# A change to a kernel

A Trainium2 kernel in Tile for eight cores. Each change is traced through the code before it is run; then its result is given, and at the end why.

## The inputs

From the reference program:

~~~python
kernel_name = 'mk_flamingo_gated_d1_seqx_r4_cf50c5'
~~~

The reference program's inputs, by name, type and shape, before any split over the cores:

~~~text
x: bfloat16 [8, 256, 512]
ctx_2048: bfloat16 [8, 256, 512]
g_xattn: bfloat16 [1]
g_ffn: bfloat16 [1]
L0_xattn_Wq: bfloat16 [512, 512]
L0_xattn_Wk: bfloat16 [128, 512]
L0_xattn_Wv: bfloat16 [128, 512]
L0_xattn_Wfc: bfloat16 [512, 512]
L0_xattn_bfc: bfloat16 [512]
L0_ffn_router_weight: bfloat16 [8, 512]
L0_ffn_sh_gate: bfloat16 [2048, 512]
L0_ffn_sh_up: bfloat16 [2048, 512]
L0_ffn_sh_down: bfloat16 [512, 2048]
L0_ffn_r_gate: bfloat16 [256, 512]
L0_ffn_r_up: bfloat16 [256, 512]
L0_ffn_r_down: bfloat16 [512, 256]
~~~

## The kernel

This version passes the check below.

~~~python
from concourse import mybir
from concourse.masks import make_identity
from concourse.replica_groups import get_cc_xor_peer_info
BF = mybir.dt.bfloat16
F32 = mybir.dt.float32
I32 = mybir.dt.int32
AF = mybir.ActivationFunctionType
OP = mybir.AluOpType
AX = mybir.AxisListType
ALL = ("core_a", "core_b", "hbm")
SHIFT, OFF = 0.28, (-64.0, 60.0)
PAD = 12
S_LO, S_HI = 1e-32, 1e34
def input_shard_spec():
    return {
        "x": (ALL, None, None),
        "ctx_2048": (ALL, None, None),
        "L0_xattn_Wfc": (ALL, None),
        "L0_ffn_sh_gate": (ALL, None),
        "L0_ffn_sh_up": (ALL, None),
        "L0_ffn_sh_down": (None, ALL),
        "L0_ffn_r_gate": (ALL, None),
        "L0_ffn_r_up": (ALL, None),
        "L0_ffn_r_down": (ALL, None),
    }
def kernel(tc, ins, outs):
    nc = tc.nc
    out = outs[0]
    from contextlib import ExitStack
    PE, ACT, DVE, POOL = mybir.EngineType.PE, mybir.EngineType.Activation, mybir.EngineType.DVE, mybir.EngineType.Pool
    with ExitStack() as ctx:
        cst = ctx.enter_context(tc.sbuf_pool(name="cst", bufs=1))
        wk = ctx.enter_context(tc.sbuf_pool(name="wk", bufs=2))
        ps = ctx.enter_context(tc.psum_pool(name="ps", bufs=1))
        def T(shape, dt, name):
            return cst.tile(shape, dt, name=name)
        def bank(tag, shape, dt=F32, bufs=1):
            return ps.tile(list(shape), dt, name=tag, tag=tag, bufs=bufs)
        SC = lambda shape=(128, 2, 512), dt=F32: bank("sc", shape, dt, bufs=2)
        GU = lambda shape=(128, 512), dt=F32: bank("gu", shape, dt, bufs=2)
        M = lambda shape=(128, 512), dt=F32: bank("m", shape, dt)
        DN = lambda shape=(128, 512), dt=F32: bank("dn", shape, dt)
        cs = lambda c: slice(c * 128, (c + 1) * 128)
        ctx.enter_context(tc.manual_schedule(engines={PE, ACT, DVE, POOL}))
        x_sb = T([128, 2, 512], BF, "x_sb")
        ctx_sb = T([128, 2, 512], BF, "ctx_sb")
        wk_sb = T([128, 512], BF, "wk_sb")
        wv_sb = T([128, 512], BF, "wv_sb")
        wq_sb = T([128, 4, 512], BF, "wq_sb")
        fc_sb = T([64, 512], BF, "fc_sb")
        g_sb = T([128, 2, 512], BF, "g_sb")
        u_sb = T([128, 2, 512], BF, "u_sb")
        d_sb = T([128, 4, 256], BF, "d_sb")
        rg_sb = T([32, 512], BF, "rg_sb")
        ru_sb = T([32, 512], BF, "ru_sb")
        rd_sb = T([64, 256], BF, "rd_sb")
        rt_sb = T([8, 512], BF, "rt_sb")
        bfc_sb = T([128, 512], BF, "bfc_sb")
        gx_sb = T([128, 2], BF, "gx_sb")
        xv = ins["x"][0].rearrange("(t p) d -> p t d", p=128)
        wqv = ins["L0_xattn_Wq"].rearrange("(b p) d -> p b d", p=128)
        gv = ins["L0_ffn_sh_gate"].rearrange("(b p) d -> p b d", p=128)
        uv = ins["L0_ffn_sh_up"].rearrange("(b p) d -> p b d", p=128)
        sp, aq = nc.sync.dma_start, nc.scalar.dma_start
        sp(out=x_sb[:, 0], in_=xv[:, 0])
        aq(out=wq_sb[:, 0:2], in_=wqv[:, 0:2])
        sp(out=wk_sb[:], in_=ins["L0_xattn_Wk"][:, :])
        aq(out=ctx_sb[:], in_=ins["ctx_2048"][0].rearrange("(t p) d -> p t d", p=128))
        sp(out=x_sb[:, 1], in_=xv[:, 1])
        sp(out=fc_sb[:], in_=ins["L0_xattn_Wfc"][:, :])
        sp(out=rg_sb[:], in_=ins["L0_ffn_r_gate"][:, :])
        sp(out=ru_sb[:], in_=ins["L0_ffn_r_up"][:, :])
        sp(out=g_sb[:, 0], in_=gv[:, 0])
        sp(out=u_sb[:, 0], in_=uv[:, 0])
        sp(out=wq_sb[:, 2:4], in_=wqv[:, 2:4])
        sp(out=wv_sb[:], in_=ins["L0_xattn_Wv"][:, :])
        sp(out=gx_sb[:, 0:1], in_=ins["g_xattn"][:].partition_broadcast(128))
        sp(out=gx_sb[:, 1:2], in_=ins["g_ffn"][:].partition_broadcast(128))
        sp(out=g_sb[:, 1], in_=gv[:, 1])
        sp(out=u_sb[:, 1], in_=uv[:, 1])
        sp(out=d_sb[:], in_=ins["L0_ffn_sh_down"].rearrange("(b p) d -> p b d", p=128))
        sp(out=rd_sb[:], in_=ins["L0_ffn_r_down"][:, :])
        sp(out=rt_sb[:], in_=ins["L0_ffn_router_weight"][:, :])
        sp(out=bfc_sb[:], in_=ins["L0_xattn_bfc"][:].partition_broadcast(128))
        wz = T([128, 512], BF, "wz")
        nc.vector.memset(wz[:].bitcast(F32), 0.0)
        mhalf = T([128, 1], F32, "mhalf")
        nc.vector.memset(mhalf[:], -0.5)
        warm = T([128, 1], F32, "warm")
        nc.scalar.activation(warm[:], mhalf[:], AF.Exp)
        ones = T([128, 128], BF, "ones")
        nc.gpsimd.memset(ones[:], 1.0)
        ident = T([128, 128], BF, "ident")
        make_identity(nc, ident[:])
        va = T([128, 2, 8, 17], BF, "va")
        nc.gpsimd.memset(va[:], 1.0)
        par = T([128, 2], F32, "par")
        for r in range(2):
            nc.vector.tensor_reduce(par[:, r:r + 1], ident[:].rearrange("p (j e) -> p j e", e=32)[:, :, 16 * r:16 * r + 16], axis=AX.XY, op=OP.add)
        qm, km = T([128, 1], BF, "qm"), T([128, 1], BF, "km")
        for m_, o in zip((qm, km), OFF):
            nc.vector.memset(m_[64:65, :], o)
        wqT = T([128, 4, 4, 128], BF, "wqT")
        wkT = T([128, 4, 128], BF, "wkT")
        wvT = T([128, 4, 128], BF, "wvT")
        V, A, G = nc.vector.tensor_copy, nc.scalar.copy, nc.gpsimd.tensor_copy
        def ln_stats(src, tagp):
            st = wk.tile([128, 6], F32, name=tagp + "st")
            nc.vector.bn_stats(st[:], src)
            return ln_rest(st, tagp)
        def ln_rest(st, tagp):
            mv = wk.tile([128, 2], F32, name=tagp + "mv")
            nc.vector.bn_aggr(mv[:], st[:])
            ve = wk.tile([128, 1], F32, name=tagp + "ve")
            nc.vector.tensor_scalar(ve[:], mv[:, 1:2], 1e-5, None, op0=OP.add)
            rs = wk.tile([128, 1], F32, name=tagp + "rs")
            nc.gpsimd.tensor_tensor(rs[:], ve[:], mhalf[:], op=OP.pow)
            return mv, rs
        def ln_apply(dst, src, mv, rs):
            nc.vector.tensor_scalar(dst, src, mv[:, 0:1], rs[:], op0=OP.subtract, op1=OP.mult)
        ctxT = T([128, 4, 256], BF, "ctxT")
        xn = T([128, 2, 512], BF, "xn")
        xnT = T([128, 2, 4, 128], BF, "xnT")
        kT = T([128, 2, 256], BF, "kT")
        qT = T([128, 2, 512], BF, "qT")
        def wq_T(b, pt):
            for c in range(4):
                nc.tensor.transpose(pt[:, c, :], wq_sb[:, b, cs(c)], ident[:])
        def wq_cp(b, pt, cp):
            cp(wqT[:, :, :, 32 * b:32 * b + 32].rearrange("p c h (g d) -> p c g h d", d=16),
               pt[:].rearrange("p c (g h d) -> p c g h d", g=2, d=16))
        def T4(pt, src, cols=4):
            for c in range(cols):
                nc.tensor.transpose(pt[:, c, :], src[:, cs(c)], ident[:])
        LO, HI, FULL = slice(0, 64), slice(64, 128), slice(0, 128)
        def q_mm(t, rr, pq, hhs=range(4)):
            for hh in hhs:
                for c in range(4):
                    nc.tensor.matmul(pq[rr, cs(hh % (pq.shape[1] // 128))], wqT[:, c, hh, rr], xnT[:, t, c, :], start=(c == 0), stop=(c == 3))
        def q_cp(t, rr, pq, cp, c=slice(0, 512)):
            cp(qT[rr, t, c], pq[rr, c] if pq.shape[1] == 512 else pq[rr, :])
        def k_mm(pk, kt):
            for c in range(4):
                nc.tensor.matmul(pk[:, cs(kt)], wkT[:, c, :], ctxT[:, c, cs(kt)], start=(c == 0), stop=(c == 3))
        def k_cp(pk, r, kt):
            nc.vector.tensor_scalar(kT[:, r, cs(kt)], pk[:, cs(kt)], par[:, r:r + 1], None, op0=OP.mult)
        def heat(tile_, n):
            for _ in range(n):
                nc.tensor.matmul(tile_, ones[:], wz[:, 0:tile_.shape[-1]], start=True, stop=True)
        P = [T([128, 2, 2, 2, 4, 128], BF, f"P{s}") for s in range(2)]
        at = [T([128, 512], BF, f"at{t}") for t in range(2)]
        aT = [T([128, 4, 128], BF, f"aT{t}") for t in range(2)]
        den = T([128, 4, 16], F32, "den")
        def p2_tile(t, s, k, mT=None):
            kt, r2 = k // 2, k % 2
            sc = SC()
            for i in range(2):
                r = slice(64 * s + 32 * i, 64 * s + 32 * i + 32)
                nc.tensor.matmul(sc[:, i, :], kT[r, r2, cs(kt)], qT[r, t, :], start=True, stop=(mT is None))
                if mT is not None:
                    nc.tensor.matmul(sc[:, i, :], mT[0][r, r2, :], mT[1][r], start=False, stop=True)
            nc.scalar.activation(P[s][:, kt, r2].rearrange("p i h q -> p (i h q)"), sc[:].rearrange("p i n -> p (i n)"), AF.Exp,
                                 scale=0.25, bias=cb[:] if mT is None else 0.0)
        def quad(t, k):
            kt, r2 = k // 2, k % 2
            sc = [SC(), SC()]
            for s in range(2):
                for i in range(2):
                    r = slice(64 * s + 32 * i, 64 * s + 32 * i + 32)
                    nc.tensor.matmul(sc[s][:, i, :], kT[r, r2, cs(kt)], qT[r, t, :], start=True, stop=True)
            for s in range(2):
                nc.scalar.activation(P[s][:, kt, r2].rearrange("p i h q -> p (i h q)"), sc[s][:].rearrange("p i n -> p (i n)"), AF.Exp, scale=0.25, bias=cb[:])
        def av(t, s, pool=None):
            po = (pool or M)([128, 16, 17])
            for kt, r2 in ((0, 0), (0, 1), (1, 0), (1, 1)):
                for i in range(2):
                    for hh in range(4):
                        j = 2 * i + r2
                        nc.tensor.matmul(po[:, 4 * j + hh, :], P[s][:, kt, r2, i, hh, :], va[:, kt, 4 * s + j, :],
                                         start=(kt == 0 and j == 0 and hh == 0), stop=(kt == 1 and j == 3 and hh == 3))
            rc = den[:, 2 * t + s, :].rearrange("p (h o) -> p h o", o=1)
            nc.vector.reciprocal(rc, po[:, :, 16:17])
            nc.vector.tensor_tensor(at[t][:, s * 256:(s + 1) * 256].rearrange("p (h d) -> p h d", d=16),
                                    po[:, :, 0:16], rc.broadcast_to([128, 16, 16]), op=OP.mult)
        def at_T(t, s, pool, cp):
            pa = pool([128, 2, 128], BF)
            T4(pa, at[t][:, s * 256:(s + 1) * 256], 2)
            cp(aT[t][:, 2 * s:2 * s + 2, :], pa[:])
        pA = T([128, 512], BF, "pA")
        pB = T([128, 1024], BF, "pB")
        pC = T([128, 1024], BF, "pC")
        pD = T([128, 1152], BF, "pD")
        aA = T([128, 8, 512], BF, "aA")
        aB = T([128, 8, 1024], BF, "aB")
        aC = T([128, 8, 1024], BF, "aC")
        aD = T([128, 8, 1152], BF, "aD")
        rtT = T([128, 4, 8], BF, "rtT")
        def tr(groups, cps, pool=None):
            pt = (pool or GU)([128, sum(n * len(srcs) for _, srcs, n in groups)], BF)
            o = 0
            for _, srcs, n in groups:
                for sap in srcs:
                    nc.tensor.transpose(pt[:, o:o + n], sap, ident[0:n, 0:n])
                    o += n
            o = 0
            for (dst, srcs, n), cp in zip(groups, cps):
                if cp is not None:
                    cp(dst, pt[:, o:o + n * len(srcs)])
                o += n * len(srcs)
        def send(a, p):
            with tc.collective(replica_groups=[list(range(8))], shared_outs=[a[:]], sems=1) as cc:
                inc = cc.remote_dma_broadcast_einops(a[:], p[:], remote_sem=cc.sems[0], repeat="R p f -> S p R f")
                cc.wait_inc(cc.sems[0], inc, acquire=[a[:]])
        bufs = [(aA, pA), (aB, pB), (aC, pC), (aD, pD)]
        wide = ExitStack()
        cc = wide.enter_context(tc.collective(replica_groups=[list(range(8))], shared_outs=[a[:] for a, _ in bufs], sems=len(bufs)))
        def put(i):
            a, p = bufs[i]
            inc = cc.remote_dma_broadcast_einops(a[:], p[:], remote_sem=cc.sems[i], repeat="R p f -> S p R f")
            assert inc == 16
        def take(i):
            cc.wait_inc(cc.sems[i], 16, acquire=[bufs[i][0][:]])
        C4 = lambda t_: [t_[:, cs(c)] for c in range(4)]
        cv = lambda a, o, c, n: a[:, :, o:o + c * n].rearrange("p r (c n) -> p r c n", c=c)
        fcw = cv(aA, 0, 4, 64)
        rgw, ruw = cv(aA, 256, 4, 32), cv(aA, 384, 4, 32)
        gw = [cv(aB, 0, 4, 128), cv(aC, 0, 4, 128)]
        uw = [cv(aB, 512, 4, 128), cv(aC, 512, 4, 128)]
        dw = aD[:, :, 0:1024]
        rdw = cv(aD, 1024, 2, 64)
        rgp = T([128, 2, 4, 128], BF, "rgp")
        rup = T([128, 2, 4, 128], BF, "rup")
        x1 = T([128, 2, 512], F32, "x1")
        xn2T = T([128, 2, 4, 128], BF, "xn2T")
        tg = T([128, 2], F32, "tg")
        tgh = T([128, 1], F32, "tgh")
        bt = T([128, 512], F32, "bt")
        xb = T([128, 2, 512], F32, "xb")
        def fc_mm(t, s, pf):
            for h in range(2):
                for c in (2 * s, 2 * s + 1):
                    nc.tensor.matmul(pf[h][:], aT[t][:, c, :], fcw[:, 4 * h:4 * h + 4, c, :], start=(c == 0), stop=(c == 3))
        def chain1(t, pf):
            st = wk.tile([128, 2, 6], F32, name="l2st")
            hc = [slice(256 * h, 256 * h + 256) for h in range(2)]
            for h in range(2):
                nc.vector.scalar_tensor_tensor(x1[:, t, hc[h]], pf[h][:].rearrange("p r n -> p (r n)"), tg[:, 0:1], xb[:, t, hc[h]], op0=OP.mult, op1=OP.add)
            for h in range(2):
                nc.vector.bn_stats(st[:, h, :], x1[:, t, hc[h]])
            return ln_rest(st, "l2")
        def chain2(t, ln, mid=None):
            mv, rs = ln
            xc = wk.tile([128, 512], BF, name="xc")
            nc.vector.tensor_scalar(xc[:], x1[:, t, :], mv[:, 0:1], None, op0=OP.subtract)
            if mid is not None:
                mid()
            xn2 = wk.tile([128, 512], BF, name="xn2")
            nc.vector.tensor_scalar(xn2[:], xc[:], rs[:], None, op0=OP.mult)
            return xn2
        def chain3(t, xn2, pool, cp=V):
            pa = pool([128, 4, 128], BF)
            T4(pa, xn2)
            cp(xn2T[:, t], pa[:])
        ys = [T([128, 8, 512], BF, f"ys{t}") for t in range(2)]
        CUTS = [(0, 256), (256, 384), (384, 512)]
        yh = [T([128, 8, 256], BF, f"yh{i}") for i in range(2)]
        hs = [[T([128, 2, 128], BF, f"h{t}{k}") for k in range(9)] for t in range(2)]
        cw = [T([128, 1], F32, f"cw{t}") for t in range(2)]
        rhs = lambda t, c: xn2T[:, t, c, :]
        def router(t):
            pl = M([128, 8])
            for c in range(4):
                nc.tensor.matmul(pl[:], rhs(t, c), rtT[:, c, :], start=(c == 0), stop=(c == 3))
            top = wk.tile([128, 8], F32, name="top")
            nc.vector.max(top[:], pl[:])
            nt = wk.tile([128, 1], F32, name="nt")
            nc.vector.tensor_scalar(nt[:], top[:, 0:1], -1.0, None, op0=OP.mult)
            e2 = wk.tile([128, 2], F32, name="e2")
            sm = wk.tile([128, 1], F32, name="sm")
            nc.scalar.activation(e2[:], top[:, 0:2], AF.Exp, bias=nt[:], accum_out=sm[:])
            def rest():
                rs = wk.tile([128, 1], F32, name="rsm")
                nc.vector.reciprocal(rs[:], sm[:])
                w2 = wk.tile([128, 2], F32, name="w2")
                nc.vector.tensor_scalar(w2[:], e2[:], rs[:], None, op0=OP.mult)
                nc.vector.tensor_reduce(cw[t][:], w2[:], axis=AX.X, op=OP.add)
                nc.vector.tensor_tensor(cw[t][:], cw[t][:], tgh[:], op=OP.mult)
            return rest
        def gu(t, k, pg, mid=None, early=False):
            if k == 0:
                ws = [lambda c, w=w, q=q: w[:, q, c, :] for w in (rgp, rup) for q in range(2)]
            else:
                b, rp = (k - 1) // 4, (k - 1) % 4
                ws = [lambda c, w=w[b], r=2 * rp + i: w[:, r, c, :] for w in (gw, uw) for i in range(2)]
            th = wk.tile([128, 2, 128], F32, name="th", bufs=3)
            for n, w in enumerate(ws):
                if n == 2:
                    if early:
                        nc.scalar.activation(th[:], pg[:, 0:2, :], AF.Tanh, scale=0.5)
                    if mid is not None:
                        mid()
                for c in range(4):
                    nc.tensor.matmul(pg[:, n, :], w(c), rhs(t, c), start=(c == 0), stop=(c == 3))
            if not early:
                nc.scalar.activation(th[:], pg[:, 0:2, :], AF.Tanh, scale=0.5)
            return th, pg
        def gu2(t, k, st):
            th, pg = st
            a = wk.tile([128, 2, 128], F32, name="sa", bufs=3)
            nc.vector.scalar_tensor_tensor(a[:], th[:], 1.0, pg[:, 0:2, :], op0=OP.add, op1=OP.mult)
            nc.vector.tensor_tensor(hs[t][k][:], a[:], pg[:, 2:4, :], op=OP.mult)
        x1r = [T([128, 512], F32, f"x1r{t}") for t in range(2)]
        def dn_r(t, pd):
            for q in range(2):
                nc.tensor.matmul(pd[:], hs[t][0][:, q, :], rdw[:, :, q, :], start=(q == 0), stop=(q == 1))
        def dn_e(t, pd):
            nc.vector.scalar_tensor_tensor(x1r[t][:], pd[:].rearrange("p r n -> p (r n)"), cw[t][:], x1[:, t, :], op0=OP.mult, op1=OP.add)
        def dn_s(t, k, pd):
            b, rp = (k - 1) // 4, (k - 1) % 4
            for i in range(2):
                nc.tensor.matmul(pd[:], hs[t][k][:, i, :], dw[:, 2 * rp + i, b * 512:(b + 1) * 512],
                                 start=(k == 1 and i == 0), stop=(k == 8 and i == 1))
        def dn_h(k, cut, pd):
            b, rp = (k - 1) // 4, (k - 1) % 4
            for i in range(2):
                nc.tensor.matmul(pd[:], hs[1][k][:, i, :], dw[:, 2 * rp + i, b * 512 + cut[0]:b * 512 + cut[1]],
                                 start=(k == 1 and i == 0), stop=(k == 8 and i == 1))
        def y_h(i, pd):
            b, e = CUTS[i]
            y = T([128, e - b], BF, f"yo{i}")
            nc.vector.scalar_tensor_tensor(y[:], pd[:], tgh[:], x1r[1][:, b:e], op0=OP.mult, op1=OP.add)
            return y
        def end_h(ysrc):
            n = len(CUTS)
            with tc.collective(replica_groups=[list(range(8))], shared_outs=[y[:] for y in yh], sems=n) as cc:
                for arm in tc.SwitchCoreId([POOL], n=128):
                    rank = arm.logical % 8
                    peer = get_cc_xor_peer_info(arm.logical, rank, node_id_4=arm.node_id_4)
                    for i, (b, e) in enumerate(CUTS):
                        o = b % 256
                        cc.remote_dma(yh[b // 256][:, rank, o:o + e - b], ysrc[i][:], remote_sem=cc.sems[i], pid=peer.peer_pid,
                                      routing_id=peer.peer_routing_id, dma_engine_mask=peer.peer_dma_mask)
                    if rank == 0:
                        inc = sum(bin(get_cc_xor_peer_info(arm.logical + r, r, node_id_4=arm.node_id_4).peer_dma_mask).count("1")
                                  for r in range(8))
                        for i, (b, e) in enumerate(CUTS):
                            cc.wait_inc(cc.sems[i], inc, acquire=[yh[b // 256][:]])
            for i in range(2):
                nc.sync.dma_start(out=out[:, 128:256, i * 256:(i + 1) * 256].rearrange("r p d -> p r d"), in_=yh[i][:])
        def end(t, pd):
            y = T([128, 512], BF, f"y{t}")
            nc.vector.scalar_tensor_tensor(y[:], pd[:], tgh[:], x1r[t][:], op0=OP.mult, op1=OP.add)
            send(ys[t], y)
            nc.sync.dma_start(out=out[:, t * 128:(t + 1) * 128, :].rearrange("r p d -> p r d"), in_=ys[t][:])
        G4 = (128, 4, 128)
        B4 = ([128, 4, 128], BF)
        hot = DN()
        heat(hot[:], 7)
        ln0 = ln_stats(x_sb[:, 0, :], "l1")
        q0, q1 = GU(*B4), GU(*B4)
        wq_T(0, q0)
        wq_T(1, q1)
        wq_cp(1, q1, A)
        ln_apply(xn[:, 0, :], x_sb[:, 0, :], *ln0)
        wq_cp(0, q0, V)
        px = M(*B4)
        T4(px, xn[:, 0, :])
        V(xnT[:, 0], px[:])
        pc = SC(*B4)
        T4(pc, ctx_sb[:, 0])
        A(ctxT[:, :, cs(0)], pc[:])
        pw = DN(*B4)
        T4(pw, wk_sb)
        V(wkT[:], pw[:])
        pc = SC(*B4)
        T4(pc, ctx_sb[:, 1])
        pqa, pqb = GU((128, 256)), M((128, 256))
        q_mm(0, LO, pqa, (0, 1))
        nc.vector.tensor_reduce(qm[LO, :], pqa[LO, :], axis=AX.X, op=OP.max, apply_absolute_value=True)
        q_cp(0, LO, pqa, A, slice(0, 256))
        pk = DN((128, 256))
        k_mm(pk, 0)
        nc.vector.tensor_reduce(km[LO, :], pk[LO, 0:128], axis=AX.X, op=OP.max, apply_absolute_value=True)
        k_cp(pk, 0, 0)
        q_mm(0, LO, pqb, (2, 3))
        q_cp(0, LO, pqb, A, slice(256, 512))
        A(ctxT[:, :, cs(1)], pc[:])
        pcb = SC((128, 1))
        nc.tensor.matmul(pcb[:], qm[0:65, :].broadcast_to([65, 128]), km[0:65, :], start=True, stop=True)
        cb = T([128, 1], F32, "cb")
        nc.vector.tensor_scalar(cb[:], pcb[:], -SHIFT / 16, 0.0, op0=OP.mult, op1=OP.min)
        k_cp(pk, 1, 0)
        q2, q3 = GU(*B4), GU(*B4)
        wq_T(2, q2)
        nc.scalar.activation(tg[:], gx_sb[:], AF.Tanh)
        p2_tile(0, 0, 0)
        wq_T(3, q3)
        wq_cp(2, q2, V)
        k_mm(pk, 1)
        p2_tile(0, 0, 1)
        wq_cp(3, q3, V)
        k_cp(pk, 0, 1)
        k_cp(pk, 1, 1)
        st1 = wk.tile([128, 6], F32, name="l1st")
        nc.vector.bn_stats(st1[:], x_sb[:, 1, :])
        pq = GU()
        q_mm(0, HI, pq, (0, 1))
        p2_tile(0, 0, 2)
        ln1 = ln_rest(st1, "l1")
        q_mm(0, HI, pq, (2, 3))
        q_cp(0, HI, pq, V)
        p2_tile(0, 0, 3)
        ln_apply(xn[:, 1, :], x_sb[:, 1, :], *ln1)
        ptA = M((128, 512), BF)
        tr([(pA[:, 0:256], C4(fc_sb), 64), (pA[:, 256:512], C4(rg_sb) + C4(ru_sb), 32)], [None, None], lambda *a: ptA)
        V(pA[:], ptA[:])
        put(0)
        nc.gpsimd.tensor_scalar(tgh[:], tg[:, 1:2], 0.5, None, op0=OP.mult)
        nc.gpsimd.tensor_scalar(bt[:], bfc_sb[:], tg[:, 0:1], None, op0=OP.mult)
        nc.gpsimd.tensor_tensor(xb[:, 0, :], x_sb[:, 0, :], bt[:], op=OP.add)
        p2_tile(0, 1, 0)
        pt = GU(*B4)
        T4(pt, wv_sb)
        V(wvT[:], pt[:])
        px = DN(*B4)
        T4(px, xn[:, 1, :])
        V(xnT[:, 1], px[:])
        p2_tile(0, 1, 1)
        pv = GU([128, 2, 128])
        for kt in range(2):
            for c in range(4):
                nc.tensor.matmul(pv[:, kt, :], ctxT[:, c, cs(kt)], wvT[:, c, :], start=(c == 0), stop=(c == 3))
        V(va[:, :, :, 0:16], pv[:].rearrange("p k (g d) -> p k g d", d=16))
        p2_tile(0, 1, 2)
        ptb = M([128, 1024], BF)
        tr([(pB[:], C4(g_sb[:, 0]) + C4(u_sb[:, 0]), 128)], [V], lambda *a: ptb)
        take(0)
        put(1)
        p2_tile(0, 1, 3)
        av(0, 0, DN)
        av(0, 1, GU)
        for q in range(2):
            nc.gpsimd.tensor_copy(rgp[:, q].rearrange("p c (r n) -> p r c n", r=4), rgw[:, 4 * q:4 * q + 4])
            nc.gpsimd.tensor_copy(rup[:, q].rearrange("p c (r n) -> p r c n", r=4), ruw[:, 4 * q:4 * q + 4])
        at_T(0, 0, M, A)
        pq = GU()
        q_mm(1, FULL, pq, (0, 1))
        q_cp(1, FULL, pq, A, slice(0, 256))
        pf0 = DN((128, 4, 64)), M((128, 4, 64))
        at_T(0, 1, GU, V)
        fc_mm(0, 0, pf0)
        fc_mm(0, 1, pf0)
        q_mm(1, FULL, pq, (2, 3))
        q_cp(1, FULL, pq, A, slice(256, 512))
        ln = chain1(0, pf0)
        ptc = GU([128, 1024], BF)
        tr([(pC[:], C4(g_sb[:, 1]) + C4(u_sb[:, 1]), 128)], [None], lambda *a: ptc)
        quad(1, 0)
        ptd = GU([128, 1024], BF)
        tr([(pD[:, 0:1024], [d_sb[:, o, cs(b)] for b in range(2) for o in range(4)], 128)], [None], lambda *a: ptd)
        pte = M([128, 160], BF)
        tr([(pD[:, 1024:1152], [rd_sb[:, cs(c)] for c in range(2)], 64), (rtT[:].rearrange("p c n -> p (c n)"), C4(rt_sb), 8)], [None, None], lambda *a: pte)
        xn2 = chain2(0, ln)
        V(pC[:], ptc[:])
        put(2)
        chain3(0, xn2, DN)
        quad(1, 1)
        V(pD[:, 0:1024], ptd[:])
        V(pD[:, 1024:1152], pte[:, 0:128])
        V(rtT[:].rearrange("p c n -> p (c n)"), pte[:, 128:160])
        put(3)
        nc.gpsimd.tensor_tensor(xb[:, 1, :], x_sb[:, 1, :], bt[:], op=OP.add)
        for y in yh:
            nc.gpsimd.memset(y[:].bitcast(F32), 0.0)
        take(1)
        take(2)
        s0 = gu(0, 0, GU(G4))
        rest0 = router(0)
        s1 = gu(0, 1, GU(G4), lambda: quad(1, 2))
        gu2(0, 0, s0)
        rest0()
        s0 = gu(0, 2, M(G4))
        gu2(0, 1, s1)
        s1 = gu(0, 3, DN(G4), lambda: quad(1, 3))
        gu2(0, 2, s0)
        s0 = gu(0, 4, GU(G4))
        gu2(0, 3, s1)
        s1 = gu(0, 5, GU(G4), lambda: (av(1, 0), av(1, 1, SC)), True)
        gu2(0, 4, s0)
        at_T(1, 0, M, A)
        s0 = gu(0, 6, SC(G4), lambda: at_T(1, 1, SC, A))
        gu2(0, 5, s1)
        mm = T([128, 2], F32, "mm")
        nc.vector.tensor_reduce(mm[:, 0:1], den[:], axis=AX.XY, op=OP.max)
        nc.vector.tensor_reduce(mm[:, 1:2], den[:], axis=AX.XY, op=OP.min)
        pf1 = M((128, 4, 64)), DN((128, 4, 64))
        fc_mm(1, 0, pf1)
        fc_mm(1, 1, pf1)
        s1 = gu(0, 7, SC(G4))
        ln = chain1(1, pf1)
        b0 = T([128, 1], F32, "b0")
        bad = T([128, 1], BF, "bad")
        flag = T([1, 1], I32, "flag")
        def verdict():
            nc.vector.tensor_scalar(b0[:], mm[:, 0:1], 1.0 / S_LO, None, op0=OP.is_gt)
            nc.vector.scalar_tensor_tensor(bad[:], mm[:, 1:2], 1.0 / S_HI, b0[:], op0=OP.is_lt, op1=OP.add)
        xn2 = chain2(1, ln, verdict)
        take(3)
        wide.close()
        s2 = gu(0, 8, GU(G4))
        pd0 = DN()
        dn_s(0, 1, pd0)
        pb = GU([1, 1])
        nc.tensor.matmul(pb[:], bad[:], ones[:, 0:1], start=True, stop=True)
        V(flag[:], pb[:])
        chain3(1, xn2, M, A)
        pr = GU((128, 8, 64))
        dn_r(0, pr)
        gu2(0, 6, s0)
        gu2(0, 7, s1)
        gu2(0, 8, s2)
        dn_e(0, pr)
        s0 = gu(1, 1, SC(G4))
        gu2(1, 1, s0)
        fv = nc.values_load(flag[0:1, 0:1], min_val=0, max_val=256)
        s0 = gu(1, 2, SC(G4))
        gu2(1, 2, s0)
        for k in range(2, 9):
            dn_s(0, k, pd0)
        with tc.If(fv > 0):
            Mp = T([128, 4, 128], BF, "Mp")
            nc.vector.memset(Mp[:].bitcast(F32), 0.0)
            mTs = T([128, 4, 128], BF, "mTs")
            on = T([128, 2, 128], BF, "on")
            for r2 in range(2):
                sel = wk.tile([128, 1], F32, name="sel")
                nc.vector.tensor_reduce(sel[:], ident[:].rearrange("p (j e) -> p j e", e=32)[:, :, 2 * r2:2 * r2 + 2], axis=AX.XY, op=OP.add)
                nc.vector.tensor_scalar(on[:, r2, :], ones[:], sel[:], None, op0=OP.mult)
            for t in range(2):
                for s in range(2):
                    for i in range(2):
                        for r2 in range(2):
                            r = slice(64 * s + 32 * i, 64 * s + 32 * i + 32)
                            o = 64 * s + 32 * i + 2 * r2
                            sc = SC((128, 4, 256))
                            for hh in range(4):
                                nc.tensor.matmul(sc[:, hh, :], qT[r, t, cs(hh)], kT[r, r2, :], start=True, stop=True)
                            mx = wk.tile([128, 4], F32, name="mx")
                            nc.vector.tensor_reduce(mx[:], sc[:], axis=AX.X, op=OP.max, negate=True)
                            V(Mp[:, :, o], mx[:])
                            nc.vector.tensor_tensor(Mp[:, :, o + 1], mx[:], Mp[:, :, o], op=OP.subtract)
                    pm = M([128, 4, 128], BF)
                    for hh in range(4):
                        nc.tensor.transpose(pm[:, hh, :], Mp[:, hh, :], ident[:])
                    V(mTs[:], pm[:])
                    for k in range(4):
                        p2_tile(t, s, k, (on, mTs))
                    av(t, s)
                    at_T(t, s, GU, V)
                pf = GU((128, 4, 64)), GU((128, 4, 64))
                fc_mm(t, 0, pf)
                fc_mm(t, 1, pf)
                chain3(t, chain2(t, chain1(t, pf)), M)
            router(0)()
            for k in range(9):
                gu2(0, k, gu(0, k, GU(G4)))
            pr = GU((128, 8, 64))
            dn_r(0, pr)
            dn_e(0, pr)
            for k in range(1, 9):
                dn_s(0, k, pd0)
            for k in (1, 2):
                gu2(1, k, gu(1, k, GU(G4)))
            heat(GU()[:], PAD)
        rest1 = router(1)
        s0 = gu(1, 3, SC(G4))
        end(0, pd0)
        rest1()
        s1 = gu(1, 0, GU(G4))
        gu2(1, 3, s0)
        s0 = gu(1, 4, SC(G4))
        gu2(1, 0, s1)
        s1 = gu(1, 5, GU(G4))
        gu2(1, 4, s0)
        s0 = gu(1, 6, SC(G4))
        gu2(1, 5, s1)
        s1 = gu(1, 7, GU(G4))
        gu2(1, 6, s0)
        pr = M((128, 8, 64))
        dn_r(1, pr)
        dn_e(1, pr)
        s0 = gu(1, 8, SC(G4))
        gu2(1, 7, s1)
        ysrc = []
        for i, (cut, pool) in enumerate(zip(CUTS, (DN, M, GU, GU))):
            pd = pool((128, cut[1] - cut[0]))
            for k in range(1, 9):
                if i == 0 and k == 8:
                    gu2(1, 8, s0)
                dn_h(k, cut, pd)
            ysrc.append(y_h(i, pd))
        end_h(ysrc)
~~~

## The check

Each version is built for the chip and then run in the instruction-level simulator with its race detector on. The run must end, and the outputs must be finite and agree with the reference within bounds. A version can fail by a data race, a semaphore race, a deadlock, NaN or inf, wrong values, a read of memory that it has not written, or a refusal by the build. The simulator fills memory that was never written with NaN and refuses most reads of bytes that still belong to an earlier tile. Tile gives a tile its slot at its first write; tiles of one tag take their slots in the order in which the code first writes them, while other ready work may be reordered; a deadlock over slots is found when the kernel is built.

## Change 1, to the kernel above

~~~diff
--- before.py
+++ after.py
@@ -104,22 +104,31 @@
         wkT = T([128, 4, 128], BF, "wkT")
         wvT = T([128, 4, 128], BF, "wvT")
         V, A, G = nc.vector.tensor_copy, nc.scalar.copy, nc.gpsimd.tensor_copy
-        def ln_stats(src, tagp):
-            st = wk.tile([128, 6], F32, name=tagp + "st")
-            nc.vector.bn_stats(st[:], src)
-            return ln_rest(st, tagp)
-        def ln_rest(st, tagp):
-            mv = wk.tile([128, 2], F32, name=tagp + "mv")
+        sts = {}
+        def ln_tile(name, n):
+            st = T([128, 6 * n + 3], F32, name)
+            nc.gpsimd.memset(st[:, 6 * n:6 * n + 2], 0.0)
+            nc.gpsimd.memset(st[:, 6 * n + 2:6 * n + 3], 512 * 1e-5)
+            sts[name] = st
+        ln_tile("sta0", 1)
+        ln_tile("sta1", 1)
+        ln_tile("stb0", 2)
+        ln_tile("stb1", 2)
+        def ln_rest(st):
+            mv = wk.tile([128, 2], F32, name="mv")
             nc.vector.bn_aggr(mv[:], st[:])
-            ve = wk.tile([128, 1], F32, name=tagp + "ve")
-            nc.vector.tensor_scalar(ve[:], mv[:, 1:2], 1e-5, None, op0=OP.add)
-            rs = wk.tile([128, 1], F32, name=tagp + "rs")
-            nc.gpsimd.tensor_tensor(rs[:], ve[:], mhalf[:], op=OP.pow)
+            rs = wk.tile([128, 1], F32, name="rs")
+            nc.gpsimd.tensor_tensor(rs[:], mv[:, 1:2], mhalf[:], op=OP.pow)
             return mv, rs
-        def ln_apply(dst, src, mv, rs):
-            nc.vector.tensor_scalar(dst, src, mv[:, 0:1], rs[:], op0=OP.subtract, op1=OP.mult)
+        def ln_apply(src, mv, rs, mid=None):
+            xc = wk.tile([128, 512], BF, name="xc")
+            nc.vector.tensor_scalar(xc[:], src, mv[:, 0:1], None, op0=OP.subtract)
+            if mid is not None:
+                mid()
+            xn = wk.tile([128, 512], BF, name="xn")
+            nc.vector.tensor_scalar(xn[:], xc[:], rs[:], None, op0=OP.mult)
+            return xn
         ctxT = T([128, 4, 256], BF, "ctxT")
-        xn = T([128, 2, 512], BF, "xn")
         xnT = T([128, 2, 4, 128], BF, "xnT")
         kT = T([128, 2, 256], BF, "kT")
         qT = T([128, 2, 512], BF, "qT")
@@ -241,22 +250,15 @@
                 for c in (2 * s, 2 * s + 1):
                     nc.tensor.matmul(pf[h][:], aT[t][:, c, :], fcw[:, 4 * h:4 * h + 4, c, :], start=(c == 0), stop=(c == 3))
         def chain1(t, pf):
-            st = wk.tile([128, 2, 6], F32, name="l2st")
+            st = sts[f"stb{t}"]
             hc = [slice(256 * h, 256 * h + 256) for h in range(2)]
             for h in range(2):
                 nc.vector.scalar_tensor_tensor(x1[:, t, hc[h]], pf[h][:].rearrange("p r n -> p (r n)"), tg[:, 0:1], xb[:, t, hc[h]], op0=OP.mult, op1=OP.add)
             for h in range(2):
-                nc.vector.bn_stats(st[:, h, :], x1[:, t, hc[h]])
-            return ln_rest(st, "l2")
+                nc.vector.bn_stats(st[:, 6 * h:6 * h + 6], x1[:, t, hc[h]])
+            return ln_rest(st)
         def chain2(t, ln, mid=None):
-            mv, rs = ln
-            xc = wk.tile([128, 512], BF, name="xc")
-            nc.vector.tensor_scalar(xc[:], x1[:, t, :], mv[:, 0:1], None, op0=OP.subtract)
-            if mid is not None:
-                mid()
-            xn2 = wk.tile([128, 512], BF, name="xn2")
-            nc.vector.tensor_scalar(xn2[:], xc[:], rs[:], None, op0=OP.mult)
-            return xn2
+            return ln_apply(x1[:, t, :], *ln, mid)
         def chain3(t, xn2, pool, cp=V):
             pa = pool([128, 4, 128], BF)
             T4(pa, xn2)
@@ -356,15 +358,16 @@
         B4 = ([128, 4, 128], BF)
         hot = DN()
         heat(hot[:], 7)
-        ln0 = ln_stats(x_sb[:, 0, :], "l1")
+        nc.vector.bn_stats(sts["sta0"][:, 0:6], x_sb[:, 0, :])
+        ln0 = ln_rest(sts["sta0"])
         q0, q1 = GU(*B4), GU(*B4)
         wq_T(0, q0)
         wq_T(1, q1)
         wq_cp(1, q1, A)
-        ln_apply(xn[:, 0, :], x_sb[:, 0, :], *ln0)
+        xn = ln_apply(x_sb[:, 0, :], *ln0)
         wq_cp(0, q0, V)
         px = M(*B4)
-        T4(px, xn[:, 0, :])
+        T4(px, xn)
         V(xnT[:, 0], px[:])
         pc = SC(*B4)
         T4(pc, ctx_sb[:, 0])
@@ -401,16 +404,15 @@
         wq_cp(3, q3, V)
         k_cp(pk, 0, 1)
         k_cp(pk, 1, 1)
-        st1 = wk.tile([128, 6], F32, name="l1st")
-        nc.vector.bn_stats(st1[:], x_sb[:, 1, :])
+        nc.vector.bn_stats(sts["sta1"][:, 0:6], x_sb[:, 1, :])
         pq = GU()
         q_mm(0, HI, pq, (0, 1))
         p2_tile(0, 0, 2)
-        ln1 = ln_rest(st1, "l1")
+        ln1 = ln_rest(sts["sta1"])
         q_mm(0, HI, pq, (2, 3))
         q_cp(0, HI, pq, V)
         p2_tile(0, 0, 3)
-        ln_apply(xn[:, 1, :], x_sb[:, 1, :], *ln1)
+        xn = ln_apply(x_sb[:, 1, :], *ln1)
         ptA = M((128, 512), BF)
         tr([(pA[:, 0:256], C4(fc_sb), 64), (pA[:, 256:512], C4(rg_sb) + C4(ru_sb), 32)], [None, None], lambda *a: ptA)
         V(pA[:], ptA[:])
@@ -423,7 +425,7 @@
         T4(pt, wv_sb)
         V(wvT[:], pt[:])
         px = DN(*B4)
-        T4(px, xn[:, 1, :])
+        T4(px, xn)
         V(xnT[:, 1], px[:])
         p2_tile(0, 1, 1)
         pv = GU([128, 2, 128])
~~~

### Trace

1. Hunks in order.
 - Helpers: `ln_stats` goes. `ln_tile` builds four constant tiles `sta0`, `sta1` ([128, 9]) and `stb0`, `stb1` ([128, 15]) with two Pool memsets each. `ln_rest` loses its `ve` add, and its tags become `mv` and `rs`. `ln_apply` becomes two passes through the `wk` tags `xc` and `xn`. The constant [128, 2, 512] tile `xn` goes.
 - `chain1` writes columns 0:6 and 6:12 of `stb{t}`; `chain2` calls `ln_apply`, and tag `xn2` goes.
 - Call sites: `bn_stats` into `sta0[:, 0:6]`, `T4(px, xn)`, `bn_stats` into `sta1[:, 0:6]`, `xn = ln_apply(...)`, and the second `T4(px, xn)`.

2. The tile bytes. With n=1, columns 6:8 get 0.0 and column 8 gets 512e-5 = 0.00512. `bn_stats` fills 0:6, so all 9 columns are written. With n=2, columns 12:14 get 0.0 and column 14 gets 0.00512; `bn_stats` fills 0:6 and 6:12, so all 15 are written. `bn_aggr(mv[:], st[:])` reads exactly those columns. Nothing unwritten is read.

3. What does the extra triple mean? `bn_stats` gives 6 values for one input run and the old `chain1` joined two runs of 6, which suits two triples per run. If a triple is (count, mean, count times variance), the added one is (0, 0, 0.00512). Count stays 512, since a whole row is 512 and two halves are 256 + 256. The mean is unchanged, and the variance becomes (M2 + 0.00512)/512 = var + 1e-5. That is precisely the epsilon removed with `ve`. A zero count at the end causes no zero divisor: a pairwise merge divides by 512 + 0. The Trainium skill does not say the triple's layout or whether an odd number of triples (3 or 5) is accepted. Both lengths, 9 and 15, are multiples of three. This remains the main uncertainty.

4. Should the layout hold variance without the count factor, the zero-weight triple would only drop epsilon, a small effect for rows of ordinary variance. A different field order could be worse, but the memset values fit the order count, mean, scaled variance.

5. `rs` is now `nc.gpsimd.tensor_tensor(rs[:], mv[:, 1:2], mhalf[:], op=OP.pow)`. All operands are fp32 in SBUF and [128, 1]; `mv[:, 1:2]` starts at byte 4, a multiple of its element size. Pool never touches PSUM here. Its input is written by DVE's `bn_aggr`, and Tile sets that wait, as it did from `ve`. The removed DVE instruction carried only a wait for `mv`, which the pow now takes itself.

6. Are the memsets ordered before `bn_aggr`? They are Pool writes on a tile that DVE reads, both through tile accesses, so Tile records the dependency. They stand in code before `bn_stats`, and before any pow in the Pool order. A Pool memset depends on nothing in DVE's later work, so no cycle forms. The two memsets write disjoint columns and every Q7 core stays on its own partitions.

7. Tags `mv` and `rs` with 2 slots. First writes run ln0 (slot 0), ln1 (slot 1), `chain1(0)` (slot 0), `chain1(1)` (slot 1), then two in the `If`. The third needs ln0's readers finished: the pow and the two `ln_apply` passes, all issued long before. The fourth needs ln1's readers, which precede `ptA`. `chain1(0)`'s statistics are last read in `chain2(0)`, before `chain1(1)` writes anything. Inside the `If`, `chain2(t, chain1(t, pf))` consumes each pair at once. At most two sets live together, and in fact mostly one.

8. Tags `xc` and `xn`. `xn` from t=0 is read by `T4(px, xn)` before the `M` evacuation; from t=1 it is read after `put(0)`, into `DN`. Does the rebound Python name lose the first tile too early? The first `T4` is traced before `xn = ln_apply(x_sb[:, 1, :], *ln1)`, so it names the right tile. Third use, in `chain2(0)`, waits for PE transposes that precede `quad(1, 0)`; those wait on no later DVE write. The fourth use waits for the `DN` transposes, likewise past. DVE and PE cannot block one another here.

9. `T4` takes `src[:, cs(c)]`. `xn` is [128, 512] BF, so the four slices are 0:128 through 384:512, matching the old `xn[:, 0, :]`. Output `px` is still a BF bank, copied into `xnT[:, 0]` and then `xnT[:, 1]`.

10. `ln_apply(x1[:, t, :], *ln, mid)` binds src, mv, rs and mid correctly; `verdict` still runs between the two DVE passes. Input sites leave `mid` as None. Subtracting and rounding to BF, then scaling and rounding again, adds one bf16 rounding to the first norm; the second norm has always taken that form, and the error is about one part in 256 at most.

11. The `If` body rewrites `stb0` and `stb1` columns 0:12 only. Columns 12:15 keep the constants, so a second `bn_aggr` still adds epsilon. The earlier `bn_aggr` reads are complete under Tile's WAR tracking.

12. Leftovers: no printed line still calls `ln_stats`, uses `st1`, or indexes `xn[:, t, :]`. Names `sta0`, `sta1`, `stb0` and `stb1` are distinct from the other constants. Space: removed `xn` (2048 B) and `xn2` (two of 1024 B) against new `xn` (two of 1024 B); the small tiles add about 200 B. Total falls.

13. Weighing: ordering, slots and shapes all close. The riskiest access is `bn_aggr` over a handmade third or fifth triple; step 3's arithmetic, with every column covered by the memsets and `bn_stats`, favours equality with the old variance plus epsilon. The forecast is a pass, with the residual risk in the builder or simulator rejecting or misreading that triple.

Verdict before the run: it passes the check (chance of passing: 84 in 100).

### Result

The version passed the check.

## Why change 1 passed

A near version deadlocked:

~~~text
concourse.bass_interp.DeadlockException: Deadlock detected!
Tile b0_934 (needed by I-939, InstTensorScalarPtr from kernel.py::507) is waiting for a slot of tag 'b0' (without tag= or offset=, a tile's tag is its name) of pool 'cst' (bufs=1); all of that tag's slots are held by b0_171.
If the tiles on a line above must be live at the same time, raise bufs= for their tag or give some of them another tag.
Core 0, ins I-940, InstTensorScalarPtr from kernel.py::508 deadlocked waiting for instruction I-939, InstTensorScalarPtr from kernel.py::507 to complete in instruction I-940
[cut]
~~~

From that version to this one:

~~~diff
--- before.py
+++ after.py
@@ -111,8 +111,8 @@
             nc.gpsimd.memset(st[:, 6 * n + 2:6 * n + 3], 512 * 1e-5)
             sts[name] = st
-        ln_tile("a0", 1)
-        ln_tile("a1", 1)
-        ln_tile("b0", 2)
-        ln_tile("b1", 2)
+        ln_tile("sta0", 1)
+        ln_tile("sta1", 1)
+        ln_tile("stb0", 2)
+        ln_tile("stb1", 2)
         def ln_rest(st):
             mv = wk.tile([128, 2], F32, name="mv")
@@ -251,5 +251,5 @@
                     nc.tensor.matmul(pf[h][:], aT[t][:, c, :], fcw[:, 4 * h:4 * h + 4, c, :], start=(c == 0), stop=(c == 3))
         def chain1(t, pf):
-            st = sts[f"b{t}"]
+            st = sts[f"stb{t}"]
             hc = [slice(256 * h, 256 * h + 256) for h in range(2)]
             for h in range(2):
@@ -359,6 +359,6 @@
         hot = DN()
         heat(hot[:], 7)
-        nc.vector.bn_stats(sts["a0"][:, 0:6], x_sb[:, 0, :])
-        ln0 = ln_rest(sts["a0"])
+        nc.vector.bn_stats(sts["sta0"][:, 0:6], x_sb[:, 0, :])
+        ln0 = ln_rest(sts["sta0"])
         q0, q1 = GU(*B4), GU(*B4)
         wq_T(0, q0)
@@ -405,9 +405,9 @@
         k_cp(pk, 0, 1)
         k_cp(pk, 1, 1)
-        nc.vector.bn_stats(sts["a1"][:, 0:6], x_sb[:, 1, :])
+        nc.vector.bn_stats(sts["sta1"][:, 0:6], x_sb[:, 1, :])
         pq = GU()
         q_mm(0, HI, pq, (0, 1))
         p2_tile(0, 0, 2)
-        ln1 = ln_rest(sts["a1"])
+        ln1 = ln_rest(sts["sta1"])
         q_mm(0, HI, pq, (2, 3))
         q_cp(0, HI, pq, V)
~~~

The place that could most easily have broken is the set of names given to the new constants. Pool `cst` has `bufs=1`, and `T` passes only `name`, so a tile's tag is its name: two tiles of one name share one slot. `verdict` writes another constant, `b0 = T([128, 1], F32, "b0")`. This version uses `ln_tile("stb0", 2)`, so the two tags differ and each tile keeps its own slot.

The near version wrote `ln_tile("b0", 2)`. Its message says `b0_934`, needed by I-939, waits for the only slot of tag `b0`, held by `b0_171`; I-940 waits for I-939. These fit the two instructions in `verdict`. The earlier tile cannot be released there, because `chain1(0, pf)` uses it again inside `with tc.If(fv > 0)`. That block waits for `flag`, which comes from `bad`, which comes from the later `b0`. So the release follows the write that needs it.

The rule of one tag per name comes from the message and the code. The names `a0`, `a1` and `b1` match no other constant, so only `b0` collided. Tile stopped the build, so nothing reached a chip.

The trace in hindsight. The forecast was right. Step 12 decided it: the four names are "distinct from the other constants". It did not name `verdict`'s `b0`, the nearest collision, and step 13 ranked the `bn_aggr` triple as riskier.

Step 5's "carried only a wait for `mv`" leaves out a slot dependency: tag `l2ve` had two slots and four uses, two before the `If` and two in it, so its third and fourth writes also depended on earlier pow readers. DVE had by then read the `rs` of those pows in `chain2`, so that dependency was already met and no fault follows.

Steps 3 and 4 rested on a guess about the triple's layout. The pass shows that the simulator accepts 9 and 15 columns and that values agree within bounds; whether epsilon is reproduced exactly, and what the chip does, is not run. The other counts hold when recounted.

To carry over. When a change adds or renames tiles in a `bufs=1` pool whose tag defaults to the name, compare every new name with every tile name in that pool, including those made in nested functions. For a match, check whether the older tile is still accessed after the newer one's first write, conditional blocks included.
